# A change to a kernel

A Trainium2 kernel in raw Bass. Each change is traced through the code before it is run; then its result is given, and at the end why.

## The inputs

The reference program's inputs, by name, type and shape:

~~~text
L0_attn_x: float32 [4, 1024, 256]
L0_attn_W_xproj: float32 [130, 256]
L0_attn_dt_bias: float32 [2]
L0_attn_A_log: float32 [2]
L0_attn_D: float32 [2]
L0_ffn_w1: float32 [256, 1024]
L0_ffn_b1: float32 [1024]
L0_ffn_w2: float32 [1024, 256]
L0_ffn_b2: float32 [256]
L1_attn_Wqkv: float32 [256, 768]
L1_attn_bqkv: float32 [768]
L1_attn_Wout: float32 [256, 256]
L1_attn_bout: float32 [256]
L1_attn_omega: float32 [2, 16, 16, 32]
L1_attn_quad_nodes: float32 [2]
L1_attn_quad_weights: float32 [2]
L1_ffn_router_w: float32 [8, 256]
L1_ffn_expert_bias: float32 [8]
L1_ffn_w1: float32 [8, 512, 256]
L1_ffn_w3: float32 [8, 512, 256]
L1_ffn_w2: float32 [8, 256, 512]
L1_ffn_sw1: float32 [2, 512, 256]
L1_ffn_sw3: float32 [2, 512, 256]
L1_ffn_sw2: float32 [2, 256, 512]
~~~

## The kernel

This version passes the check below. Parts that the changes do not touch are left out, as marked.

~~~python
from contextlib import ExitStack
import numpy as np
import concourse.bass as bass
from concourse import mybir
F32 = mybir.dt.float32
I32 = mybir.dt.int32
ALU = mybir.AluOpType
ACT = mybir.ActivationFunctionType
AX = mybir.AxisListType
P = 128
BATCH, SEQ, D = 4, 1024, 256
KD = D // P
# ... lines 13 to 23 left out
EXPERTS, SHARED, TOPK, HID = 8, 2, 2, 512
HM = HID // P
F32R = mybir.dt.float32r
WCOLS = 2 * KD * HID + HM * D
# ... lines 28 to 31 left out
GROUPS = (TILES * P * TOPK - EXPERTS) // SLOT + EXPERTS
# ... lines 33 to 35 left out
XW = D + 4
# ... lines 37 to 57 left out
def rsqrt(chain, v, r, t, ti, ready=None):
# ... lines 59 to 61 left out
    for n in range(3):
# ... lines 63 to 65 left out
        if n == 2 and ready is not None:
# ... lines 67 to 102 left out
QKT_AT = XTS_AT + 2 * KD * TOK * 4
# ... lines 104 to 119 left out
class Ahead:
    def __init__(self, nc, ctx, base):
# ... lines 122 to 130 left out
        self.stage = [at("stage0", [P, 2, 2, TOK], XR_AT, F32R), at("stage1", [P, 2, 2, TOK], RAW_AT, F32R)]
# ... lines 132 to 138 left out
        self.xr = at("xr", [P, 2, BATCH, XW], XR_AT)
# ... lines 140 to 149 left out
class Routed:
    def __init__(self, nc, ctx, ahead):
# ... lines 152 to 155 left out
        self.xr = nc.alloc_sbuf_tensor_at("e_xr", [P, 2, SLOT // P, XW], F32, offset=ahead.base + ROUTED_XR_AT)
# ... lines 157 to 161 left out
def stack_pair(sp, ahead, t):
    g = t % QUAD
    for n, part in enumerate((0, 0, 1)):
        sp.dma_start(ahead.fs[t // QUAD][n * MF:(n + 1) * MF, g].bitcast(F32), ahead.stage[t // QUAD][g * MF:(g + 1) * MF, part].bitcast(F32)).then_inc(ahead.stacked[t], 16)
# ... lines 166 to 175 left out
def phase_mixer(nc, x, xt, w, per_head, masks, w1, b1, w2, b2, later, ident, x2, xg, zeros_done, arow, drow,
# ... lines 177 to 182 left out
    with ExitStack() as ctx:
# ... lines 184 to 220 left out
        xr = at("xr", [P, 2, BATCH, D], QKT_AT)
# ... lines 222 to 228 left out
        after = at("after", [P, NB * P], SQ_AT)
# ... lines 230 to 240 left out
        G, T = (1, 3), (2, 0)
# ... lines 242 to 292 left out
        def _(sp):
# ... lines 294 to 315 left out
            sp.dma_start(xr[:, 0], x[0]).then_inc(xr_in[0], 16)
# ... lines 317 to 328 left out
            sp.dma_start(xr[:, 1], x[1]).then_inc(xr_in[1], 16)
# ... lines 330 to 333 left out
            def body(i, k):
                more = has_ssd(i) and (not isinstance(i, int) or i + 2 < STEPS)
                if more:
# ... lines 337 to 342 left out
                    sp.dma_start(xr[:, k], x[i + 2]).then_inc(xr_in[k], 16)
# ... lines 344 to 403 left out
        def _(pe):
# ... lines 405 to 417 left out
            def rows_of(i, k):
# ... lines 419 to 424 left out
                for b in range(BATCH):
                    for hd in range(HEADS0):
                        cols = slice(hd * HEADDIM0, (hd + 1) * HEADDIM0)
                        pe.matmul(ps[:, Y + b // HALF, (b % HALF) * D + hd * HEADDIM0:(b % HALF) * D + (hd + 1) * HEADDIM0],
                                  mt[:, b * HEADS0 + hd, :], xr[:, k, b, cols], start=b % HALF == 0 and hd == 0, stop=False, skip_group_check=True)
# ... lines 430 to 435 left out
            def state_of(i, k):
                for hd in range(HEADS0):
                    for b in (0, 2, 1, 3):
                        hf = halves[b // HALF]
                        mm = pe.matmul(ps[hf, ST, (b % HALF) * D + hd * HEADDIM0:(b % HALF) * D + (hd + 1) * HEADDIM0],
                                       bs[:, 2 * (b % HALF) + b // HALF, hd, :], xr[:, k, b, hd * HEADDIM0:(hd + 1) * HEADDIM0], start=True, stop=True, skip_group_check=True)
# ... lines 442 to 568 left out
        def _(act):
            act.dma_start(heads[:], per_head.partition_broadcast(P)).then_inc(s["heads_in"], 16)
            for dst, src in ((ids[:], ident), (tri[:], masks[0]), (strict[:], masks[1]), (ones[:], masks[2])):
                act.dma_start(dst, src).then_inc(s["masks_in"], 16)
            act.dma_start(after[:], later).then_inc(s["later_in"], 16)
            for dst, src in ((b1s[:], b1), (b2s[:], b2.partition_broadcast(P))):
                act.dma_start(dst, src).then_inc(s["bias_in"], 16)
# ... lines 576 to 675 left out
        def _(ve):
# ... lines 677 to 758 left out
            def mixed(i, k):
                ve.wait_ge(s["y_done"], i + 1)
                wait(ve, "x1_ready", i)
                for half in range(2):
                    for hd in range(HEADS0):
                        bb, cols = slice(half * HALF, (half + 1) * HALF), slice(hd * HEADDIM0, (hd + 1) * HEADDIM0)
                        last = ve.scalar_tensor_tensor(zz[:, bb, cols], xr[:, k, bb, cols], dsk[:, hd:hd + 1],
# ... lines 766 to 915 left out
def phase_attention(nc, x2, x0_in, bout, masks, x3, routed_w, wlo, ps, ids, rows_out, x2_stored, x3_stored, early, x0, fc, ahead, shared_w):
    with ExitStack() as ctx:
# ... lines 918 to 923 left out
        xr = x0
        z = ahead.zz[:, BATCH:2 * BATCH]
        xts, fs, stage, stacked, nrm, nrmi, bq, qk, sq = ahead.xts, ahead.fs, ahead.stage, ahead.stacked, ahead.nrm, ahead.nrmi, ahead.bq, ahead.qk, ahead.sq
# ... lines 927 to 1034 left out
        def _(sp):
# ... lines 1036 to 1050 left out
            def body(i):
# ... lines 1052 to 1061 left out
                if is_step(i + 2) and (not isinstance(i, int) or i + 2 < STEPS):
                    sp.wait_ge(s["x_done"], x_index(i, "FT", 1) + 1)
                    sp.dma_start(xr[:], x2[i + 2]).then_inc(s["x_in"], 16)
# ... lines 1065 to 1069 left out
                if isinstance(i, int) and i == LAST:
# ... lines 1071 to 1073 left out
                    for n in range(2):
                        sp.dma_start(ahead.xr[:, n, :, 0:D], x3[n]).then_inc(ahead.x_in[n], 16)
# ... lines 1076 to 1173 left out
        def _(pe):
# ... lines 1175 to 1179 left out
            def x_step(i, name, a, n):
                step = step_of(i, name, a)
                xp = x_bank(i, name, a)
                before = {("FQ", 0): ("FT", 1), ("BC", 1): ("BO", 3), ("BW", 0): ("BC", 1)}.get((name, a))
                fresh = n - 1
                if before is not None:
# ... lines 1186 to 1189 left out
                if name == "FT":
# ... lines 1191 to 1195 left out
                    for b in range(BATCH):
                        mm = pe.transpose(ps[:, xp, b * P:(b + 1) * P], xr[:, b, a * P:(a + 1) * P], ids[:])
# ... lines 1198 to 1276 left out
            def turn_shared_rows():
                pe.wait_ge(ahead.x_in[0], 16)
                pe.wait_ge(s["clip_done"], PAIRS_ALL)
                for kd in range(KD):
                    for b in range(BATCH):
                        mm = pe.transpose(ps[:, FB + kd, b * P:(b + 1) * P], ahead.xr[:, 0, b, kd * P:(kd + 1) * P], ids[:])
                mm.then_inc(ahead.turned, 1)
            def body(i):
                for t in range(PAIRS):
                    x_steps(i, t, Z_)
                    if pair(i, t, 0) is not None:
                        features(i, t)
                    x_steps(i, t, A_)
                    if pair(i, t, 1) is not None:
# ... lines 1291 to 1293 left out
                    if pair(i, t, 2) is not None:
# ... lines 1295 to 1312 left out
        def high_of(name, a):
            return stage[a % KD][:, 0, a // KD, :] if name in ("FM", "FN") else {"FT": xts, "BC": ctxt}[name][:, 0, a, :]
        def low_of(name, a):
            return stage[a % KD][:, 1, a // KD, :] if name in ("FM", "FN") else {"FT": xts, "BC": ctxt}[name][:, 1, a, :]
        @block.scalar
        def _(act):
# ... lines 1319 to 1374 left out
            def body(i):
                for t in range(PAIRS):
                    x_high(i, t, Z_)
                    x_high(i, t, A_)
                    if pair(i, t, 0) is not None:
                        exponentials(*pair(i, t, 0))
                    if pair(i, t, 1) is not None:
                        key_rows(*pair(i, t, 1))
                    x_high(i, t, B_)
                    if pair(i, t, 2) is not None:
# ... lines 1385 to 1405 left out
        def _(ve):
            pre = Chain(ve, s["pre_own"], 0)
            def x_evac(i, t, point):
                for _, _, name, a, n, h in x_at(i, t, point):
                    step = step_of(i, name, a)
                    src = ps[:, x_bank(i, name, a), :]
                    if name in HI:
                        ve.wait_ge(s["x_hi"], h + 1)
                        ins = ve.tensor_tensor(low_of(name, a), src, high_of(name, a).bitcast(F32), ALU.subtract)
                    else:
                        ve.wait_ge(s["x_done"], n + 1)
                        if name == "FQ":
# ... lines 1418 to 1421 left out
                            ins = ve.tensor_tensor(qk[:, a, :], src, bq[:, 0:2 * D], ALU.add)
                        elif name in ("FU", "FV"):
                            if a == 0:
                                wait(ve, "va_ready", step)
                            ins = ve.tensor_tensor(vnext[:, 2 * a:2 * a + 2, :], src.rearrange("p (b n) -> p b n", b=2),
                                                   bq[:, 2 * D:].unsqueeze(1).to_broadcast([P, 2, D]), ALU.add)
                        elif name == "BO":
                            ch = Chain(ve, s["bo_own"], 2)
                            ch.turn(4 * step + a)
                            got = src.rearrange("p (n w) -> p n w", w=VP)
# ... lines 1432 to 1438 left out
                        else:
# ... lines 1440 to 1442 left out
                            ins = ve.tensor_tensor(z[:, 2 * a:2 * a + 2].rearrange("p b d -> p (b d)"), src,
# ... lines 1444 to 1525 left out
            def body(i):
# ... lines 1527 to 1529 left out
                if front:
                    norm.turn(i)
                for t in range(PAIRS):
                    x_evac(i, t, Z_)
                    if pair(i, t, 0) is not None:
                        clip(*pair(i, t, 0))
                    x_evac(i, t, A_)
                    if isinstance(i, int) and i == 0 and t == 1:
                        ve.wait_ge(s["weights_in"], WEIGHTS)
                        ve.wait_ge(s["cleared"], 1)
                    if pair(i, t, 1) is not None:
                        mask(*pair(i, t, 1))
                    if is_step(i - 2) and not last_rows(i) and t == 0:
                        rows.turn(i - 2)
                        rows.n = BATCH
                        row_moments(rows)
                    if is_step(i - 2) and not last_rows(i) and t == 1:
                        row_guess(rows)
                    if front and t == 3:
                        squares(norm, i + 1, 1)
                    if front and t == 4:
                        norm_newton(norm, False)
                    x_evac(i, t, B_)
                    if front and t == 2:
                        squares(norm, i + 1, 0)
                    if pair(i, t, 2) is not None:
                        new_state(*pair(i, t, 2))
                    x_evac(i, t, C_)
                    if front and t == 3:
                        norm_guess(norm)
                    if front and t == 4:
                        norm_newton(norm, False)
                        norm_newton(norm, True)
                        norm.end()
                    if isinstance(i, int) and i == 0:
                        previous_rows(t)
                    if back and t == 7 and not last_rows(i):
                        rows.turn(i - 1)
                        row_stats(rows, i)
                    if isinstance(i, int) and i == LAST and 6 <= t < 8:
                        shared_low(t - 6)
                    if last_rows(i) and t == 2:
                        row_chain(rows, i)
                    if last_rows(i) and t == 3:
                        high_shared_rows()
                        low_shared_rows()
            ve.memset(state[:], 0.0).then_inc(s["cleared"], 1)
            body(0)
            body(1)
            with ve.Fori(2, LAST) as i:
                body(i)
            body(LAST)
            body(STEPS)
def phase_shared(nc, x3, x3_stored, xs_stored, ps, ids, rows_out, sw, rw, rb, masks, xs, routed_w, wall, wall_in, pos, pay, tile_expert, tile_expert_f, zeros_done, xg, ahead, shared_hl, routed):
    E = EXPERTS
    with ExitStack() as ctx:
        def sb(name, shape, dt=F32):
            return ctx.enter_context(nc.sbuf_tensor("d_" + name, shape, dt))
        def sem(name):
            return ctx.enter_context(nc.semaphore("d_" + name))
        whl, tri, xr, xhl = ahead.whl, ahead.tri, ahead.xr, ahead.xhl
        fence = sb("fence", [P, (AFTER_XHL - WHL_AT) // 4])
        ones = nc.alloc_sbuf_tensor_at("d_ones", [P, P], F32, offset=ahead.base + ONES_AT)
        xts = sb("xts", [P, KD, TOK])
        act_h = sb("act_h", [P, 2, TOK])
        g = sb("g", [P, 2, TOK])
        ghl = sb("ghl", [P, 4, 2, TOK], F32R)
        z = rows_out
        names = ("consts_in", "iota_set", "xt_ready", "logits_done", "lg_ready",
                 "silu_done", "g_ready", "ghi_ready", "glo_ready", "g_used", "z_ready", "paid", "stage_in", "staged",
                 "last_ready", "last_out", "kept_out", "diff_ready", "ex_ready", "sel_ready", "sums_done", "sums_read", "routed", "own")
        s = {n: sem(n) for n in names}
        s["stored"] = xs_stored
        s["raw_hi"], s["raw_lo"], s["turned"], s["xhi_ready"], s["xlo_ready"], s["h_done"] = (
            ahead.raw_hi, ahead.raw_lo, ahead.turned, ahead.xhi_ready, ahead.xlo_ready, ahead.h_done)
        x_in, raw_in = ahead.x_in, ahead.raw_in
        rows_in = [sem(f"rows_in{n}") for n in range(2, STEPS)]
        scattered = [sem(f"scattered{k}") for k in range(2)]
        block = ctx.enter_context(nc.Block())
        NM = SHARED * HM
# ... lines 1610 to 1615 stand in the diff
        whlf = whl[:].rearrange("p t e n -> p t (e n)")
        spare = lambda e, lo, n: wall[:, e, lo:lo + n]
        both = wall[:].rearrange("p e n -> p (e n)")
        rows = both[:, 4 * WCOLS:6 * WCOLS].rearrange("p (i b d) -> p i b d", b=BATCH, d=D)
        raw = ahead.raw[:]
        kept = both[:, 4 * WCOLS:6 * WCOLS].rearrange("p (i k n) -> p i k n", k=KD, n=TOK)
        stage = both[:, 6 * WCOLS:6 * WCOLS + 2 * BATCH * XW].rearrange("p (k b d) -> p k b d", k=2, b=BATCH)
        used = [0]
        def small(*shape):
            n = 1
            for d in shape:
                n *= d
            lo = used[0]
            used[0] += n
            assert used[0] <= WCOLS
            flat_ = wall[:, 3, lo:lo + n]
            if len(shape) == 1:
                return flat_
            if len(shape) == 2:
                return flat_.rearrange("p (a b) -> p a b", b=shape[1])
            return flat_.rearrange("p (a b c) -> p a b c", b=shape[1], c=shape[2])
        lg, cand, oh0, oh1, incl, tmp = (small(TILES, E) for _ in range(6))
        ohs = (oh0, oh1)
        m_ = small(2, TILES)
        idx, ex = small(TILES), small(TILES)
        tot, cum = small(E, TILES), small(E, TILES)
        cnt, cnti = small(6, E), small(E).bitcast(I32)
        te, tf = small(GROUPS + 1, E), small(GROUPS + 1)
        posf, prob = small(TOPK, TILES), small(TOPK, TILES)
        iota, ioti = small(E), small(E).bitcast(I32)
        gidx, gidxi = small(GROUPS + 1), small(GROUPS + 1).bitcast(I32)
        rowi = small(STEPS, BATCH).bitcast(I32)
        rws, rbs = small(KD, E), small(E)
        last_z = ahead.zz[:, BATCH:2 * BATCH]
        last_stats, last_small, last_smalli = small(BATCH, 6), small(6, BATCH), small(BATCH).bitcast(I32)
        def rows_of(n):
            return xr[:, n, :, 0:D] if n < 2 else rows[:, n - 2]
        def turned(n):
            return xts[:] if n < 2 else kept[:, n - 2]
        def first_weights(eng):
            eng.wait_ge(s["routed"], 1)
            eng.wait_ge(wall_in, 16 * EXPERTS)
            eng.wait_ge(s["kept_out"], 16 * SHARED)
            eng.wait_ge(s["g_used"], NM * (LAST - 1) + HM)
        @block.sync
        def _(sp):
            def load_rows(n):
                sp.dma_start(rows[:, n - 2], x3[n]).then_inc(rows_in[n - 2], 16)
            def load_expert(e):
                sp.dma_start(wall[:, e], routed_w[:, e]).then_inc(wall_in, 16)
            for dst, src in ((rws, rw), (rbs, rb.partition_broadcast(P)), (ones[:], masks[2])):
                sp.dma_start(dst, src).then_inc(s["consts_in"], 16)
            swf = sw.rearrange("p e n -> p (e n)")
            for n in range(2, STEPS - 2):
                if n + 1 < NCH:
                    sp.dma_start(raw[:, (n + 1) * CC:(n + 2) * CC], swf[:, (n + 1) * CC:(n + 2) * CC]).then_inc(raw_in[n + 1], 16)
                load_rows(n)
            sp.wait_ge(x3_stored, PRIMED + 16 * (STEPS - 1))
            load_rows(STEPS - 2)
            for e in range(3):
                load_expert(e)
            sp.wait_ge(s["last_out"], 1)
            sp.dma_start(x3[STEPS - 1], z[:]).then_inc(x3_stored, 16)
            sp.wait_ge(x3_stored, PRIMED + 16 * STEPS)
            load_rows(STEPS - 1)
            sp.wait_ge(s["raw_lo"], NCH)
            for n in range(2):
                sp.dma_start(stage[:, n, :, 0:D], x3[n]).then_inc(s["stage_in"], 16)
            load_expert(7)
            xgv = xg.rearrange("(n b p) d -> n p b d", p=P, b=SLOT // P)
            for i in range(LAST):
                k = i % 2
                if i == LAST - 1:
                    sp.wait_ge(x_in[LAST % 2], 16 * (LAST // 2 + 1))
                    sp.dma_start(xs[LAST], xr[:, LAST % 2, :, 0:D]).then_inc(s["stored"], 16)
                    sp.wait_ge(s["staged"], 2 * ROWS)
                    for kk in range(2):
                        sp.wait_ge(scattered[kk], ROWS * (PAIR - 1))
                    for kk in range(2):
                        sp.dma_start(routed.xr[:, kk], xgv[kk]).then_inc(routed.x_in[kk], 16)
                    sp.dma_start(routed.paid[:], xgv[:, :, :, D:XW].rearrange("n p b d -> p n b d")).then_inc(routed.paid_in, 16)
                sp.wait_ge(s["z_ready"], i + 1)
                sp.dma_start(xs[i], z[:]).then_inc(s["stored"], 16)
                if i + 2 < STEPS:
                    sp.dma_start(xr[:, k, :, 0:D], x3[i + 2]).then_inc(x_in[k], 16)
                if i == 1:
                    sp.wait_ge(s["xhi_ready"], i + 3)
                    sp.wait_ge(s["routed"], 1)
                    load_expert(3)
                if i == 2:
                    for e in range(SHARED):
                        sp.dma_start(shared_hl[:, e], whl[:, :, e].bitcast(F32)).then_inc(s["kept_out"], 16)
                if i == 3:
                    sp.wait_ge(s["xlo_ready"], i + 3)
                    load_expert(4)
                if i == 4:
                    sp.wait_ge(s["staged"], 2 * ROWS)
                    load_expert(6)
                if i == 5:
                    sp.wait_ge(s["xlo_ready"], LAST)
                    load_expert(5)
            sp.wait_ge(s["kept_out"], 16 * SHARED)
        @block.gpsimd
        def _(gp):
            gp.iota(ioti, [[1, E]], channel_multiplier=0).then_inc(s["iota_set"], 1)
            gp.iota(gidxi, [[SLOT, GROUPS + 1]], channel_multiplier=0).then_inc(s["iota_set"], 1)
            gp.iota(rowi, [[P, STEPS], [SEQ, BATCH]], channel_multiplier=1).then_inc(s["iota_set"], 1)
# ... lines 1723 to 1743 stand in the diff
            first_weights(gp)
            first_ = expert_of(gp, tile_expert, 0)
            gp.tensor_copy(routed.whl[:, 0, 0, PART[2]], wall[:, first_, PART[2]]).then_inc(routed.whi_gp, 1)
            gp.wait_ge(routed.whi_gp, 1)
            gp.tensor_tensor(routed.whl[:, 0, 1, PART[2]], wall[:, first_, PART[2]], routed.whl[:, 0, 0, PART[2]].bitcast(F32),
                             ALU.subtract).then_inc(routed.down_lo_in[0], 16)
        @block.tensor
        def _(pe):
            def transposes(src):
                for kd in range(KD):
                    for b in range(BATCH):
                        mm = pe.transpose(ps[:, T + kd, b * P:(b + 1) * P], src[:, b, kd * P:(kd + 1) * P], ids[:])
                mm.then_inc(s["turned"], 1)
            def turn_for_logits(n):
                if n < 2:
                    pe.wait_ge(x_in[n], 16)
                else:
                    pe.wait_ge(rows_in[n - 2], 16)
                if n > 0:
                    pe.wait_ge(s["lg_ready"], n)
                transposes(rows_of(n))
            def logits(n):
                pe.wait_ge(s["xt_ready"], n + 1)
                if n == 0:
                    pe.wait_ge(s["consts_in"], 16 * 3)
                xt = turned(n)
                for b in range(BATCH):
                    for kd in range(KD):
                        mm = pe.matmul(ps[:, T + 1, b * E:(b + 1) * E], xt[:, kd, b * P:(b + 1) * P], rws[:, kd, :],
                                       start=kd == 0, stop=kd == KD - 1)
                mm.then_inc(s["logits_done"], 1)
            def sums():
                pe.wait_ge(s["sel_ready"], 1)
                sel = tmp.rearrange("p t e -> p (t e)")
                pe.matmul(ps[:, T, 0:TILES * E], tri[:], sel, start=True, stop=True)
                pe.matmul(ps[:, T + 1, 0:TILES * E], ones[:], sel, start=True, stop=True).then_inc(s["sums_done"], 1)
            def down(i, m, first=False):
                n = NM * i + m
                pe.wait_ge(s["ghi_ready"], n + 1)
                pe.wait_ge(s["glo_ready"], n + 1)
                if m == 0:
                    wait(pe, s["z_ready"], i)
                if first and m % HM == 0:
                    pe.wait_ge(s["raw_lo"], 3 * (m // HM) + 3)
                for b in range(BATCH):
                    for q, (gp_, wp_) in enumerate(PARTS):
                        lo = W2AT + (m % HM) * D
                        mm = pe.matmul(ps[:, O + b // 2, (b % 2) * D:(b % 2 + 1) * D], ghl[:, m % 4, gp_, b * P:(b + 1) * P],
                                       whl[:, wp_, m // HM, lo:lo + D],
                                       start=m == 0 and q == 0 and b % 2 == 0, stop=m == NM - 1 and q == 2, skip_group_check=True)
                mm.then_inc(s["g_used"], 1)
            def up(k, e, m):
                for w, at in enumerate((W1AT, W3AT)):
                    for q in range(3 * KD):
                        kd, (xp, wp) = q // 3, PARTS[q % 3]
                        lo = at + kd * HID + (m % HM) * P
                        mm = pe.matmul(ps[:, H + 2 * (m % 2) + w, :], whl[:, wp, e, lo:lo + P], xhl[:, k, xp, kd, :],
                                       start=q == 0, stop=q == 3 * KD - 1)
                    mm.then_inc(s["h_done"], 1)
            def body(j, k):
                i = 2 * j + k
                zeroth, first = is_turn(j, k, 0), is_turn(j, k, 1)
                pe.wait_ge(s["xhi_ready"], i + 1)
                pe.wait_ge(s["xlo_ready"], i + 1)
                for m in range(NM):
                    n = NM * i + m
                    e, tile = m // HM, m % HM
                    if zeroth and tile == 0:
                        pe.wait_ge(s["raw_lo"], 3 * e + 2)
                    wait(pe, s["g_ready"], n - 1)
                    if not (zeroth and m == 0):
                        up(k, e, m)
                    if zeroth and m > 0:
                        logits(m - 1)
                    if first and m == 0:
                        logits(STEPS - 1)
                    if first and m == 5:
                        sums()
                    if m >= 2:
                        down(i, m - 2, zeroth)
                    elif not zeroth:
                        down(i - 1, NM + m - 2)
                    if zeroth and m > 0:
                        turn_for_logits(m)
            def turn_first_group():
                pe.wait_ge(routed.x_in[0], 16)
                for kd in range(KD):
                    for b in range(SLOT // P):
                        mm = pe.transpose(ps[:, T, kd * SLOT + b * P:kd * SLOT + (b + 1) * P], routed.xr[:, 0, b, kd * P:(kd + 1) * P], ids[:])
                mm.then_inc(routed.turned, 1)
            def first_group_tile(m):
# ... lines 1835 to 1838 left out
                pe.wait_ge(s["g_ready"], NM * LAST - 1)
# ... lines 1840 to 1848 left out
            for m in range(NM - 2, NM):
# ... lines 1850 to 1853 left out
        def _(act):
# ... lines 1855 to 1864 left out
            def body(j, k):
                i = 2 * j + k
                zeroth, first = is_turn(j, k, 0), is_turn(j, k, 1)
                for m in range(NM):
                    n = NM * i + m
# ... lines 1870 to 1875 left out
                    wait(act, s["g_used"], n - 3)
# ... lines 1877 to 1895 left out
            def high_first_group():
                act.wait_ge(routed.turned, 1)
                act.wait_ge(s["h_done"], 2 * NM * (LAST - 1))
# ... lines 1899 to 1903 left out
        def _(ve):
# ... lines 1905 to 1912 left out
            def split_kept(i, k, src):
                wait(ve, s["h_done"], 2 * NM * (i - 1))
                ve.tensor_copy(xhl[:, k, 0], src).then_inc(s["xhi_ready"], 1)
                ve.wait_ge(s["xhi_ready"], i + 1)
                ve.tensor_tensor(xhl[:, k, 1], src, xhl[:, k, 0].bitcast(F32), ALU.subtract).then_inc(s["xlo_ready"], 1)
# ... lines 1918 to 1967 left out
            def places():
# ... lines 1969 to 1971 left out
                for k in range(TOPK):
# ... lines 1973 to 1976 left out
            def output(i, k, before):
                ve.wait_ge(s["g_used"], NM * (i + 1))
                if not isinstance(i, int) or i >= 2:
                    ve.wait_ge(scattered[k], ROWS * before)
                ve.wait_ge(x3_stored, PRIMED + 16 * STEPS)
                wait(ve, s["stored"], 16 * i)
                for half in range(2):
                    bb = slice(2 * half, 2 * half + 2)
                    last_ = ve.tensor_tensor(z[:, bb], ps[:, O + half, :].rearrange("p (b d) -> p b d", b=2), xr[:, k, bb, 0:D], ALU.add)
                last_.then_inc(s["z_ready"], 1)
            def body(j, k):
                i = 2 * j + k
                zeroth, first = is_turn(j, k, 0), is_turn(j, k, 1)
                for m in range(NM):
                    n = NM * i + m
# ... lines 1992 to 2072 left out
            def low_first_group():
                src = ps[:, T, :].rearrange("p (k n) -> p k n", k=KD)
                ve.wait_ge(routed.xhi_ready, 1)
                ve.tensor_tensor(routed.xhl[:, 0, 1], src, routed.xhl[:, 0, 0].bitcast(F32), ALU.subtract).then_inc(routed.xlo_ready, 1)
# ... lines 2077 to 2079 left out
def phase_experts(nc, wall, wall_in, wlo, tile_expert, tile_expert_f, ps, ids, xg, xs, xs_stored, ahead, shared_hl, last_x3, last_xs, last_out, xs_rows, out_rows, rows_out, routed):
    SB = SLOT // P
    with ExitStack() as ctx:
# ... lines 2083 to 2086 left out
        whl, xhl, xr = routed.whl, routed.xhl, routed.xr
# ... lines 2088 to 2121 left out
        names = ("silu_done", "g_ready", "ghi_ready", "glo_ready", "g_used", "y_ready", "slot_ready", "slot_own")
# ... lines 2123 to 2126 left out
        scattered = sem("scattered")
# ... lines 2128 to 2130 left out
        T, H, O = 0, 2, 6
        part = PART
        NM = SHARED * HM
# ... lines 2134 to 2139 left out
        def _(sp):
# ... lines 2141 to 2144 left out
            def body(j, k):
                i = 2 * j + k
                if not is_turn(j, k, GROUPS - 1):
# ... lines 2148 to 2150 left out
                    wait(sp, s["g_used"], HM * i)
                    down_low(e, 1 - k)
                if not isinstance(i, int) or i + 2 < GROUPS:
                    sp.wait_ge(s["turned"], i + 1)
                    sp.dma_start(xr[:, k], xgv[i + 2]).then_inc(x_in[k], 16)
# ... lines 2156 to 2158 left out
            def shared_weights(n):
# ... lines 2160 to 2162 left out
                sp.wait_ge(s["g_used"], HM * (GROUPS - 1 + n))
# ... lines 2164 to 2171 left out
            sp.wait_ge(scattered, 16 * SB * GROUPS)
# ... lines 2173 to 2185 left out
        def _(gp):
            def high(e, k):
                gp.tensor_copy(whl[:, k, 0, part[2]], wall[:, e, part[2]]).then_inc(s["whi_gp"], 1)
            def add_rows(i, k):
                gp.wait_ge(s["y_ready"], i + 1)
                wait(gp, scattered, 16 * SB * i)
                for b in range(SB):
                    gp.indirect_dma_start(xs, bass.IndirectOffsetOnAxis(ap=slot_id[:, i, b:b + 1], axis=0), y[:, k, b, :], None,
                                          compute_op=ALU.add).then_inc(scattered, 16)
            def body(j, k):
                i = 2 * j + k
                if not is_turn(j, k, GROUPS - 1):
                    e = expert_of(gp, tile_expert, i + 1)
                    wait(gp, s["g_used"], HM * i)
# ... lines 2200 to 2206 left out
            gp.wait_ge(scattered, 16 * SB * GROUPS)
# ... lines 2208 to 2214 left out
        def _(act):
            def high(e, k):
                act.activation(whl[:, k, 0, part[1]], wall[:, e, part[1]], ACT.Copy).then_inc(s["whi_act"], 1)
            def output(i, k):
                act.wait_ge(s["g_used"], HM * (i + 1))
# ... lines 2220 to 2224 left out
            def body(j, k):
                i = 2 * j + k
                last = is_turn(j, k, GROUPS - 1)
                for m in range(HM):
# ... lines 2229 to 2232 left out
                    if m == 2 and not is_turn(j, k, 0):
                        wait(act, scattered, 16 * SB * (i - 1))
# ... lines 2235 to 2239 left out
                    wait(act, s["g_used"], n - 3)
# ... lines 2241 to 2248 left out
            for m in range(NM):
# ... lines 2250 to 2258 left out
                if m == 0:
                    act.wait_ge(scattered, 16 * SB * (GROUPS - 2))
# ... lines 2261 to 2266 left out
        def _(pe):
            def turn(k, i, rows_in):
                pe.wait_ge(x_in[k], 16 * rows_in)
                wait(pe, s["xlo_ready"], i - 1)
                for kd in range(KD):
                    for b in range(SB):
                        mm = pe.transpose(ps[:, T + k, kd * SLOT + b * P:kd * SLOT + (b + 1) * P], xr[:, k, b, kd * P:(kd + 1) * P], ids[:])
# ... lines 2274 to 2295 left out
            def down7(m):
# ... lines 2297 to 2303 left out
                for b in range(BATCH):
                    for q, (gp_, wp_) in enumerate(PARTS):
                        lo = W2AT + (m % HM) * D
                        mm = pe.matmul(ps[:, O + b // 2, (b % 2) * D:(b % 2 + 1) * D], ghl7[:, m % 4, gp_, b * P:(b + 1) * P],
                                       whl[:, SLOT_OF[e], wp_, lo:lo + D],
                                       start=m == 0 and q == 0 and b % 2 == 0, stop=m == NM - 1 and q == 2, skip_group_check=True)
                mm.then_inc(f["g7_used"], 1)
            def down(i, k, m, turn_of=None):
# ... lines 2312 to 2323 left out
                mm.then_inc(s["g_used"], 1)
# ... lines 2325 to 2354 left out
            for m in range(NM):
# ... lines 2356 to 2361 left out
            for m in range(NM - 2, NM):
                down7(m)
        @block.vector
        def _(ve):
# ... lines 2366 to 2424 left out
            def row_stats(t, src):
                ln.mark(ve.bn_stats(stats[:, t, :], src))
# ... lines 2427 to 2442 left out
            for m in range(NM):
# ... lines 2444 to 2454 left out
                for i in STATS_AT.get(m, ()):
# ... lines 2456 to 2458 left out
                if m == NM - 1:
                    scales(slice(HALF * BATCH, TILES))
            ve.wait_ge(f["g7_used"], NM)
# ... lines 2462 to 2474 left out
def build_program(nc, A, out):
# ... lines 2476 to 2487 left out
    with ExitStack() as ctx:
# ... lines 2489 to 2492 left out
        pos = sb("pos", [P, TOPK, TILES], I32)
# ... lines 2494 to 2565 left out
~~~

## The check

Each version is built for the chip and then run in the instruction-level simulator with its race detector on. The run must end, and the outputs must be finite and agree with the reference within bounds. A version can fail by a data race, a semaphore race, a deadlock, NaN or inf, wrong values, a read of memory that it has not written, or a refusal by the build. The simulator fills memory that was never written with NaN and refuses most reads of bytes that still belong to an earlier tile. The race detector takes semaphore waits and drains, with what follows from them, as order. Queue order serves between TensorE's matmuls and transposes, except in the row-tile case below; on another engine it does not order a compute instruction's write after an earlier compute instruction's read, whatever the distance. It also counts as data races, when nothing orders them, two engines on one PSUM bank and 32-partition quadrant, reads included; two matmuls from different row tiles of one tiling mode into one bank and quadrant; and two Pool instructions in which different Q7 cores both read or both write the same 16 partitions, the cores being counted from each operand's start partition. A wait on an engine's compute instruction covers its earlier compute instructions. Most reads of SBUF or PSUM bytes last written under another tensor's name are refused, padding included.

## Change 1, to the kernel above

~~~diff
--- before.py
+++ after.py
@@ -1610,6 +1610,7 @@
         PAIR = STEPS // 2
         LAST = STEPS - 1
         ROWS = 16 * BATCH * TOPK
+        IN_FLIGHT = 2
         T, H, O = 0, 2, 6
         BIG = 3.0e38
         assert W3AT == CC and W2AT == 2 * CC
@@ -1723,21 +1724,23 @@
             gp.wait_ge(zeros_done, 16 * ZERO_DMAS)
             gp.wait_ge(s["routed"], 1)
             n_paid = 0
-            def scatter(i, src, done):
+            def scatter(i, src, done, n_done):
                 gp.tensor_copy(src[:, :, D:XW], pay[:, i * BATCH:(i + 1) * BATCH, :]).then_inc(s["paid"], 1)
                 gp.wait_ge(s["paid"], n_paid)
                 for b in range(BATCH):
                     for k in range(TOPK):
                         t = i * BATCH + b
+                        if TOPK * b + k >= IN_FLIGHT:
+                            gp.wait_ge(done, ROWS * n_done + 16 * (TOPK * b + k - IN_FLIGHT + 1))
                         gp.indirect_dma_start(xg, bass.IndirectOffsetOnAxis(ap=pos[:, k, t:t + 1], axis=0), src[:, b, :], None).then_inc(done, 16)
             for i in (2, 3, 0, 4, 1, 5, 6, 7):
                 n_paid += 1
                 if i < 2:
                     gp.wait_ge(s["stage_in"], 32)
-                    scatter(i, stage[:, i], s["staged"])
+                    scatter(i, stage[:, i], s["staged"], i)
                 else:
                     gp.wait_ge(x_in[i % 2], 16 * (i // 2 + 1))
-                    scatter(i, xr[:, i % 2], scattered[i % 2])
+                    scatter(i, xr[:, i % 2], scattered[i % 2], i // 2 - 1)
             gp.wait_ge(s["staged"], 2 * ROWS)
             for k in range(2):
                 gp.wait_ge(scattered[k], ROWS * (PAIR - 1))
~~~

### Trace

1. The diff, hunk by hunk.
- `IN_FLIGHT = 2`: a new Python constant in `phase_shared`.
- `def scatter(i, src, done, n_done)`: a new argument, the number of scatters already counted on `done`.
- A new `gp.wait_ge(done, ROWS * n_done + 16 * (TOPK * b + k - IN_FLIGHT + 1))` before each indirect DMA from the third on. It touches the semaphores `staged` and `scattered[0]`, `scattered[1]`.
- The two calls pass `i` for `stage`, and `i // 2 - 1` for `xr`.
- No buffer, bank, shape or operand changes.

2. Do the bases agree with the increments? `ROWS = 16 * BATCH * TOPK` is 16 * 4 * 2 = 128, and each scatter issues 8 DMAs of 16. The order is 2, 3, 0, 4, 1, 5, 6, 7.
- `scattered[0]` takes i = 2, 4, 6, with n_done 0, 1, 2.
- `scattered[1]` takes i = 3, 5, 7, with n_done 0, 1, 2.
- `staged` takes i = 0, 1, with n_done 0, 1.

Each base equals what the earlier scatters add in full. The totals still match the closing waits `2 * ROWS` and `ROWS * (PAIR - 1)` = 384 (PAIR = 8 // 2 = 4). The bases are right.

3. Can a new wait ask for more than has been issued? Let j = TOPK * b + k. At j = 2 the threshold is base + 16, with two DMAs issued, worth base + 32. At j = 4 it is base + 48 out of base + 64. At j = 7 it is base + 96 out of base + 112. The threshold always lies one DMA below what was issued, and an issued DMA completes without further help from Pool. No cycle arises from these waits, and the waits of other engines on `scattered` and `staged` keep their totals. No deadlock.

4. What meets the wait at j = 2? For i = 2 the queue holds:
- j = 0: `gp.indirect_dma_start(xg, ..., src[:, 0, :], None).then_inc(done, 16)`, no wait before it;
- j = 1: the same with `pos[:, 1, t:t + 1]`, also no wait;
- j = 2: `gp.wait_ge(scattered[0], 16)`.

DMA 0 and DMA 1 are both in flight on one semaphore, from zero. The wait is meant for DMA 0. Does anything order DMA 1's increments after it? Both leave from Pool, but issue order does not settle completion. The Trainium skill's DMA page states that a DMA's 16 is posted by engines that finish independently, and that with two DMAs in flight on one semaphore a wait for the first's count can pass on the early increments of the second. The value 16 may be DMA 0's whole increment, DMA 1's, or a mixture. Different increments can meet this wait.

5. A middle trip and the last. At j = 4 the threshold is base + 48. DMA 2 was issued after a wait that did not identify which DMA had ended, and DMA 3 is out too, so 48 can come from any of the four. At j = 7 the threshold is base + 96 with seven DMAs issued; again one DMA's worth is left undetermined. The pattern repeats in all eight scatters, six waits each.

6. How do nearby waits use counts? `stage_in` is waited at 32, the sum of both loads. `consts_in` is waited at 48, all three loads, and `kept_out` at `16 * SHARED`. `add_rows` in `phase_experts` waits for `16 * SB * i`, everything issued before it. Those wait for all outstanding increments, so one combination alone satisfies them. Unlike those, the new waits stop short of the outstanding total.

7. Does the throttle harm data? `src` is read by the DMAs and overwritten only after the full-total waits such as `ve.wait_ge(scattered[k], ROWS * before)`. The rows of `xg` are chosen by `pos`, with ordering no weaker than before, since waits were only added. The `paid` count and `gp.wait_ge(s["paid"], n_paid)` are unchanged. No new read of unwritten bytes and no new data race follow.

8. Is the build in danger? `n_done`, `b` and `k` are Python integers, and `wait_ge` on Pool is already used on these semaphores. No operand or space changes.

9. Weighing: values and data order appear sound, and no hang arises. The fault is the ambiguous partial wait, first met at j = 2 of i = 2, present on every schedule because DMA 0 and DMA 1 are unordered there. The forecast is a semaphore race report on `scattered[0]`. The remaining doubt is whether the detector takes DMAs of one Pool queue as completing in order, which the skill does not grant.

Verdict before the run: it fails with a semaphore race (chance of passing: 9 in 100).

### Result

The version failed with a semaphore race.

~~~text
SemaphoreRace: Pool (I-7561) waits for semaphore $213 d_scattered0 >= 16, which can be met by Pool (I-7555) (incremented it to 16) and also by Pool (I-7558) (incremented it to 32): on hardware the wait may pass after either.
~~~

## Trying a fix

Step 4 found it: I-7555 and I-7558 are DMA 0 and DMA 1 of i = 2; I-7561 is the wait for 16 on `d_scattered0`. Each wait must count everything issued; draining pairs at j = 2, 4, 6 does that and leaves other engines' totals alone.

~~~diff
--- before.py
+++ after.py
@@ -1731,6 +1731,6 @@
                     for k in range(TOPK):
                         t = i * BATCH + b
-                        if TOPK * b + k >= IN_FLIGHT:
-                            gp.wait_ge(done, ROWS * n_done + 16 * (TOPK * b + k - IN_FLIGHT + 1))
+                        if TOPK * b + k > 0 and (TOPK * b + k) % IN_FLIGHT == 0:
+                            gp.wait_ge(done, ROWS * n_done + 16 * (TOPK * b + k))
                         gp.indirect_dma_start(xg, bass.IndirectOffsetOnAxis(ap=pos[:, k, t:t + 1], axis=0), src[:, b, :], None).then_inc(done, 16)
             for i in (2, 3, 0, 4, 1, 5, 6, 7):
~~~

At j = 2, 4 and 6 the threshold is base + 32, 64 and 96, exactly what Pool has issued on that semaphore, and later increments follow the wait in Pool's order. Only one combination meets it. The DMAs need nothing further from Pool, so no deadlock is added, and totals stay 256 and 384. The remaining risk is a wait in a left-out line; since order is only added, a pass is likely. Chance of passing: 94 in 100.

The patched version passed the check.

The pass bears out the cause, and the patch cures the fault; it was not run on a chip. "Each wait must count everything issued" is too strict: increments ordered after the wait, or after those it counts, may stay uncounted. Given up is the sliding overlap: a pair now drains before the next starts. As in the change, the first two DMAs of each scatter go out unthrottled, so the limit of two holds only within one scatter.

## Why change 1 failed

Among DMA increments on one semaphore, one that a wait does not count is safe only when ordered after the wait or after the increments it counted; the Trainium skill's DMA page states that nothing orders DMAs across the engines, over which the packets of DMA 0 and DMA 1 may be spread. Before the change, Pool's printed waits on `done` asked for full totals.

On a chip (not run) more than two DMAs could be in flight, but no printed buffer reuse leans on these waits, so wrong data does not follow.

The trace in hindsight. The forecast was right, and step 4 decided it. Its words "no wait before it", said of j = 0, are false: `gp.wait_ge(s["paid"], n_paid)` stands before that DMA; what is missing is any wait on `done`. The counts in steps 2, 3 and 5 hold. Step 7 leaned on left-out lines, since the callers that set `before` in `ROWS * before` are not printed. The result settles the doubt in step 9 for this wait: the detector does not take the increments of DMA 0 and DMA 1, both of one Pool queue, as landing in order on their shared semaphore.

To carry over. When a change throttles DMAs by waiting on their shared completion semaphore, compare each threshold with every increment that may reach it before the wait passes: a threshold below that total does not identify which DMA has finished, even when all come from one queue, unless the uncounted increments are ordered after the wait or after those that it counts.
